# A change to a kernel

A Trainium2 kernel in raw Bass. Each change is traced through the code before it is run; then its result is given, and at the end why.

## The inputs

From the reference program:

~~~python
kernel_name = 'mk_macaron_d1_jaxref_r8_05fe4f'
~~~

The reference program's inputs, by name, type and shape:

~~~text
L0_attn_x: float32 [8, 512, 128]
L0_attn_Wq: float32 [128, 128]
L0_attn_Wk: float32 [128, 64]
L0_attn_Wv: float32 [128, 64]
L0_attn_Wo: float32 [128, 128]
L0_attn_head_scales: float32 [8]
L0_attn_head_dirs: float32 [8, 3]
L0_ffn_gate_w: float32 [16, 128]
L0_ffn_w1: float32 [16, 128, 512]
L0_ffn_w2: float32 [16, 512, 128]
~~~

## The kernel

This version passes the check below. Parts that the changes do not touch are left out, as marked.

~~~python
from contextlib import ExitStack
import numpy as np
import concourse.bass as bass
from concourse import mybir
F32 = mybir.dt.float32
BF16 = mybir.dt.bfloat16
I32 = mybir.dt.int32
ALU = mybir.AluOpType
ACT = mybir.ActivationFunctionType
X = mybir.AxisListType.X
P = 128
B, T, D = 8, 512, 128
TOKENS = B * T
TILES = TOKENS // P
TB = T // P
H, KV, HD = 8, 4, 16
G = H // KV
SINKS = 4
E, FF = 16, 512
# ... lines 20 to 23 left out
FC = FF // P
ROW = D + 4
MEAN, RSTD, WEIGHT, TOKEN = D, D + 1, D + 2, D + 3
NOWHERE = 8000.0
# ... lines 28 to 35 stand in the diff
SINK_FROM = 2
ST = TB - SINK_FROM
def constants():
    p = np.arange(P)
    q = np.arange(P)
    tabs, cols = {}, {}
    def add(name, a):
        a = np.ascontiguousarray(a, np.float32).reshape(P, -1)
        tabs[name] = a
        cols[name] = a.shape[1]
    add("ident", np.eye(P))
    inv_freq = (np.float32(1.0) / np.float32(10000.0) ** (np.arange(0, HD, 2, dtype=np.float32) / np.float32(HD))).astype(np.float32)
    pos = (np.arange(TB)[None, :] * P + p[:, None]).astype(np.float32)
    ang = (pos[:, :, None] * inv_freq[None, None, :]).astype(np.float32)
    cos, sin = np.cos(ang), np.sin(ang)
    add("cos", np.concatenate([cos, cos], -1))
    add("sin", np.concatenate([-sin, sin], -1))
    add("descend", np.broadcast_to(E - np.arange(E), (P, E)))
# ... lines 54 to 64 stand in the diff
        cols16[name] = tabs16[name].shape[1]
    addh("identb", np.eye(P))
    prev = np.where(p[None, :] > q[:, None], 0.0, MASKED)
    own = np.where(p[None, :] <= q[:, None], 0.0, MASKED)
    addh("window", np.concatenate([prev, own], 1))
    addh("turned_window", np.concatenate([prev.T, own.T], 1))
# ... lines 71 to 85 left out
class Count:
    def __init__(self, sem):
        self.sem, self.base, self.local, self.turn = sem, 0, 0, None
    def enter(self, turn, per):
        self.base, self.local, self.turn, self.per = self.value(), 0, turn, per
    def leave(self, turns):
        assert self.local == self.per, (self.sem, self.local, self.per)
        self.base, self.local, self.turn = self.base + turns * self.per, 0, None
# ... lines 94 to 99 left out
class Bank:
    def __init__(self):
        self.last = None
    def take(self, eng, i, sem, reads, wait=lambda eng, s, value: eng.wait_ge(s, value)):
        if self.last is not None:
            s, value, at = self.last
            v = value(at if isinstance(at, int) == isinstance(i, int) else i - 1)
            if not isinstance(v, int) or v > 0:
                wait(eng, s, v)
        self.last = (sem, reads, i)
# ... lines 110 to 112 left out
def macaron(nc, x, Wq, Wk, Wv, Wo, head_scales, head_dirs, gate_w, w1, w2, out):
# ... lines 114 to 127 left out
    with ctx:
        def sb(name, shape, dt=F32):
            return ctx.enter_context(nc.sbuf_tensor(name, shape, dt))
        def sem(name):
            return ctx.enter_context(nc.semaphore(name))
        cft = sb("cft", [P, cf.shape[1]])
        cht = sb("cht", [P, ch.shape[1]], BF16)
        tab = {k: cft[:, a:b] for k, (a, b) in at.items()}
        tab16 = {k: cht[:, a:b] for k, (a, b) in ath.items()}
        ident, identb = tab["ident"], tab16["identb"]
# ... lines 138 to 161 left out
        lexp = sb("lexp", [P, TB, E])
        lsum = sb("lsum", [P, TB])
        cand = sb("cand", [P, TB, E])
        first = sb("first", [P, TB])
        onehot = sb("onehot", [P, TB, E], BF16)
        place = sb("place", [P, TB, E])
        base = sb("base", [P, E])
        slot = sb("slot", [P, TB])
# ... lines 170 to 173 left out
        pay = [sb(f"pay{i}", [P, TB, ROW]) for i in range(PAYS)]
# ... lines 175 to 182 left out
        astats = sb("astats", [P, TB, 6])
        amv = sb("amv", [P, TB, 2])
        aveps = sb("aveps", [P, TB])
        arstd = sb("arstd", [P, TB])
        anbias = sb("anbias", [P, TB])
        an = sb("an", [P, TB, D])
# ... lines 189 to 193 left out
        qk = [sb(f"qk{i}", [P, TB, HEADS, RG]) for i in range(3)]
        rtmp = sb("rtmp", [P, TB, H + KV, HD])
        dprod = sb("dprod", [P, TB, H, 3])
        dsum = sb("dsum", [P, TB, H])
        dscaled = sb("dscaled", [P, TB, H])
        qkT = sb("qkT", [P, TB, 3 * P])
        qnT = [sb(f"qnT{i}", [P, G, P]) for i in range(2)]
        ksink = sb("ksink", [P, KV * SINKS])
# ... lines 202 to 211 stand in the diff
        on = sb("on", [P, D])
        oT = sb("oT", [P, P])
        sc = [ctx.enter_context(nc.psum_tensor(f"sc{i}", [P, 2, 512], F32)) for i in range(2)]
# ... lines 215 to 220 stand in the diff
        fresh_out = [sem("fresh_out0"), sem("fresh_out1")]
        x_in = [sem("x_in0"), sem("x_in1")]
        x_copied = sem("x_copied")
        x1_in = sem("x1_in")
# ... lines 225 to 243 left out
        r_rank = sem("r_rank")
        r_based = sem("r_based")
        r_slots = sem("r_slots")
        r_payx = sem("r_payx")
        scattered = [sem(f"scattered{i}") for i in range(PAYS)]
# ... lines 249 to 258 left out
        a_var = sem("a_var")
        a_rstd = sem("a_rstd")
        a_shift = sem("a_shift")
        a_xn = sem("a_xn")
# ... lines 263 to 269 left out
        a_vs = sem("a_vs")
        a_vsink = sem("a_vsink")
# ... lines 272 to 274 left out
        s_ready = sem("s_ready")
        s_maxed = sem("s_maxed")
        sink_ready = sem("sink_ready")
        nm_ready = sem("nm_ready")
# ... lines 279 to 288 stand in the diff
        u_copied = sem("u_copied")
        u_turned = sem("u_turned")
        o_normed = sem("o_normed")
        o_turned = sem("o_turned")
        o_copied = sem("o_copied")
# ... lines 294 to 296 left out
        def wait(eng, s, value):
            if not isinstance(value, int) or value > 0:
                eng.wait_ge(s, value)
# ... lines 300 to 305 left out
        def has(i, n):
            return not isinstance(i, int) or 0 <= i < n
# ... lines 308 to 332 left out
        HALVES = (range(0, TB // 2), range(TB // 2, TB))
        LAST = 2 * B - 1
# ... lines 335 to 345 left out
        def sink_tile(b, t):
            return b * ST + t - SINK_FROM
        block = ctx.enter_context(nc.Block())
        @block.sync
        def _(sp):
# ... lines 351 to 410 left out
            for b in range(B):
                wait(sp, x1_in, 16 * b)
                sp.dma_start(xall[:, TB * b:TB * (b + 1), :], x1_b[b]).then_inc(x1_in, 16)
# ... lines 414 to 422 left out
        def _(pe):
            mm, turn = nc.tensor.matmul, nc.tensor.transpose
            bank4, bank5, bank6, bank7 = Bank(), Bank(), Bank(), Bank()
            def warm(n, into=sc[1][:, 1, :]):
                for _ in range(n):
                    mm(into, identb, cht[:, 0:512], start=True, stop=True)
            pe.wait_ge(tables_in, 48)
            bank6.take(pe, 0, gw_copied, lambda i: 1)
            turn(b6[:, 0:E], gw[:, :], ident[0:E, 0:E]).then_inc(gw_turned, 1)
            def r_turn(g, i, g_of, bank, ps, normed, ts=range(TB)):
                bank.take(pe, i, r_xnT, lambda i: g_of(i) + 1)
                for t in ts:
                    pe.wait_ge(r_xn, normed + (t + 1))
                    last = turn(ps[:, P * t:P * (t + 1)], xn[:, t, :], ident)
                last.then_inc(r_turned, 1)
            def r_logit(g, i, g_of, bank, ps, ts=range(TB)):
                pe.wait_ge(r_xnT, g + 1)
                bank.take(pe, i, r_diff, lambda i: g_of(i) + 1)
                for t in ts:
                    last = mm(ps[:, E * t:E * (t + 1)], xnT[:, t, :], gwT[:, :], start=(t == ts[0]), stop=(t == ts[-1]), skip_group_check=True)
                last.then_inc(r_logits, 1)
# ... lines 444 to 450 stand in the diff
                              onehot[:, ts[0] + t:ts[0] + t + 1, :].to_broadcast([P, n - t, E]), start=False, stop=(t == n - 1), skip_group_check=True)
                last.then_inc(r_rank, 1)
            def route_step(k):
                if has(k + 1, B):
                    r_turn(k + 1, k, lambda i: i + 1, bank4, b4, (k + 1) * TB)
# ... lines 456 to 461 left out
            def experts(phase):
                g0 = PAIRS * phase
                def turn_in(p):
                    g = p + g0
                    wait(pe, e_rows, (max(g - 2, g0) if isinstance(p, int) else g - 2) * PC)
                    for c in range(PC):
                        pe.wait_ge(e_xn, g * PC + (c + 1))
                        last = turn(b4[:, P * c:P * (c + 1)] if c < 4 else b5[:, 0:P], en[:, c, :], ident)
                    last.then_inc(e_turned, 1)
# ... lines 471 to 479 left out
                def down(p, a):
# ... lines 481 to 483 left out
                    for f in range(FC):
                        pe.wait_ge(e_gelu, (g * 2 + a) * FC + f + 1)
                        last = mm(yps[a], w2s[a][:, f, :], hT[a][:, f, :], start=(f == 0), stop=(f == FC - 1))
                    last.then_inc(e_yps[a], 1)
                def turn_back(p):
# ... lines 489 to 495 left out
                    for c in range(PC):
                        last = turn(b4[:, P * c:P * (c + 1)] if c < 4 else b5[:, 0:P], yT[:, c, :], ident)
# ... lines 498 to 531 left out
            def a_turn(bb, b):
                bank6.take(pe, b, a_xnT, lambda b: b + 4)
                for t in range(TB):
                    pe.wait_ge(a_xn, bb * TB + (t + 1))
                    last = turn(b6[:, P * t:P * (t + 1)], an[:, t, :], ident)
                last.then_inc(a_turned, 1)
            def a_project(bb, b, half):
                pe.wait_ge(a_xnT, bb + 1)
                bank6.take(pe, b, a_qkv_copied, lambda b: (b + 2) * 2 + half + 1)
                for u in range(2):
                    last = mm(b6[:, 2 * D * u:2 * D * (u + 1)], anT[:, 2 * half + u, :], wqkv[:, :],
                              start=(u == 0), stop=(u == 1), skip_group_check=True)
                last.then_inc(a_qkv, 1)
            def turn_qk(n, t, bb, b, d):
                pe.wait_ge(a_bent, bb + 1)
                bank4.take(pe, b, qk_copied, lambda b: b * TB + d + 1)
                for i in range(3):
                    last = turn(b4[:, P * i:P * (i + 1)], qk[bb % 3][:, t, KV * i:KV * (i + 1), :].rearrange("p h c -> p (h c)"), ident)
                last.then_inc(qk_turned, 1)
            def turn_qn(n, t, b):
                pe.wait_ge(nm_ready, n + 1)
                bank6.take(pe, b, qn_copied, lambda b: b * TB + t + 1)
                for g in range(G):
                    last = turn(b6[:, P * g:P * (g + 1)], qk[b % 3][:, t, KV * g:KV * (g + 1), :].rearrange("p h c -> p (h c)"), ident)
                last.then_inc(qn_turned, 1)
            def masks(n, t, h, maxed):
# ... lines 558 to 560 left out
                for jj in range(2):
                    bank = sc[h][:, jj, :].rearrange("p (b g q) -> p b g q", b=2, g=G)
                    mm(bank[:, lo:], identb, table[:, lo:].unsqueeze(2).to_broadcast([P, 2 - lo, G, P]),
                       start=True, stop=False, skip_group_check=True)
            def score(t, j, g):
                lo = 0 if t else P
                rows_j = slice(RG * j, RG * j + HD)
                bank = sc[j // 2][:, j % 2, :].rearrange("p (g k) -> p g k", g=G)
# ... lines 569 to 571 left out
            def turned_score(t, j, kb):
                rows_j = slice(RG * j, RG * j + HD + 1)
                bank = sc[j // 2][:, j % 2, :].rearrange("p (b g q) -> p b g q", b=2, g=G)
                return mm(bank[:, kb], qkT[rows_j, t - 1 + kb, G * P:], qnT[t % 2][rows_j], start=False, stop=(kb == 1), skip_group_check=True)
            def both_scores(c, tc, k, t, h):
                fresh_half, old_half = has(c, TILES), has(k, TILES)
                if old_half:
                    pe.wait_ge(qn_copied, k + 1)
# ... lines 580 to 585 left out
                for i in range(2):
# ... lines 587 to 591 left out
                    for jj in range(2):
                        if old_half and (i or t):
                            last_t = turned_score(t, 2 * (1 - h) + jj, i)
                            if i and jj:
# ... lines 596 to 614 stand in the diff
                wait(pe, u_copied, n)
                wait(pe, o_normed, n)
                pe.wait_ge(st_exp, n * 2 + 2)
                first = 0 if t else 1
                for kb in range(first, 2):
                    for j in range(KV):
                        last = mm(b5[2 * HD * j:2 * HD * (j + 1), 0:G * P], vaug[:, t - 1 + kb, j, :],
                                  probs[t % 2][:, j, kb].rearrange("p g q -> p (g q)"),
                                  start=(kb == first), stop=(t < SINK_FROM and kb == 1), skip_group_check=True)
# ... lines 624 to 641 stand in the diff
                mm(b7[:, 0:D], oT[:, :], wo[:, :], start=True, stop=True).then_inc(wo_ready, 1)
            def step(b):
                for t in range(TB):
                    k = b * TB + t
                    c, d, e, f = k + 1, k + 2, k - 1, k - 2
                    tc, td, te = (t + 1) % TB, (t + 2) % TB, (t - 1) % TB
                    be, bd = b + (t - 1) // TB, b + (t + 2) // TB
                    both_scores(c, tc, k - 1, te, 0)
                    if has(k, TILES):
                        turn_qn(k, t, b)
                    if has(f, TILES):
# ... lines 653 to 687 stand in the diff
                r_logit(full, B, lambda i: full, bank7, b7)
                turn_sums(TILES - 2)
                values(TILES - 1, TB - 1)
                sink_product(TB - 1, B - 1)
# ... lines 692 to 712 left out
            bank4.drain(pe, 0)
            bank6.drain(pe, 0)
            bank7.drain(pe, 0)
            experts(1)
        @block.scalar
        def _(act):
            act.wait_ge(gw_turned, 1)
            nc.scalar.copy(gwT[:, :], b6[:, 0:E]).then_inc(gw_copied, 1)
            def normalise(n0, dst, r, nb, done, which=range(TB)):
                for t in which:
                    nc.scalar.activation(dst[:, t, :], tiles(n0 + t, 1).rearrange("p a d -> p (a d)"), ACT.Identity,
                                         scale=r[:, t:t + 1], bias=nb[:, t:t + 1]).then_inc(done, 1)
# ... lines 725 to 727 left out
            def r_copy(g, ps=b4, ts=range(TB)):
                act.wait_ge(r_turned, g + 1)
                wait(act, r_logits, min(g, LAST))
                nc.scalar.copy(xnT[:, ts[0]:ts[-1] + 1].rearrange("p t c -> p (t c)"), ps[:, P * ts[0]:P * (ts[-1] + 1)]).then_inc(r_xnT, 1)
            def r_exps(g, ts=range(TB)):
                act.wait_ge(r_diff, g + 1)
                some = slice(ts[0], ts[-1] + 1)
# ... lines 735 to 750 left out
            def experts(phase):
# ... lines 752 to 759 left out
                def y_copy(p, a):
# ... lines 761 to 763 left out
                    nc.scalar.copy(yT[:, :, HALF * a:HALF * (a + 1)], yps[a].rearrange("p (c q) -> p c q", c=PC)).then_inc(e_yT[a], 1)
# ... lines 765 to 775 left out
            act.wait_ge(sinks_cleared, 1)
            def a_norm_wait(bb):
                wait_apart(act, a_turned, bb)
                wait_apart(act, a_shift, bb + 1)
            def qkv_copy(bb, half):
                act.wait_ge(a_qkv, bb * 2 + half + 1)
                wait(act, a_roped, bb * 2)
                ps = b6[:, :].rearrange("p (u h d) -> p u h d", u=2, d=HD)
                nc.scalar.copy(qkv[:, 2 * half:2 * half + 2], ps[:, :, 0:H + KV])
                nc.scalar.copy(vall[:, bass.ds(bb * TB + 2 * half, 2)].rearrange("p u k d -> p u (k d)"),
                               b6[:, :].rearrange("p (u c) -> p u c", u=2)[:, :, D + KV * HD:]).then_inc(a_qkv_copied, 1)
            def sums_copy(f):
# ... lines 788 to 802 stand in the diff
            def qn_copy(k, t):
                act.wait_ge(qn_turned, k + 1)
                nc.scalar.copy(qnT[t % 2][:].rearrange("p g q -> p (g q)"), b6[:, 0:G * P]).then_inc(qn_copied, 1)
            def exps(k, t, h):
                act.wait_ge(st_ready, k * 2 + h + 1)
                wait(act, pv_ready, k - 1)
                if t:
                    nc.scalar.activation(probs[t % 2][:, 2 * h:2 * h + 2].rearrange("p j b g q -> p j (b g q)"),
                                         sc[h][:], ACT.Exp).then_inc(st_exp, 1)
# ... lines 812 to 822 stand in the diff
                nc.scalar.copy(anT[:].rearrange("p t c -> p (t c)"), b6[:, :]).then_inc(a_xnT, 1)
# ... lines 824 to 840 stand in the diff
                        r_norm_wait(b - 1 + B)
# ... lines 842 to 867 stand in the diff
                exps(TILES - 1, TB - 1, 1)
                r_exps(LAST - 1)
                r_pay(B - 2)
                r_norm_wait(LAST)
                normalise((B - 1) * TB, xn, rstd[1], nbias, r_xn, HALVES[0])
                out_copy(TILES - 2)
                r_copy(LAST, turned, HALVES[0])
# ... lines 875 to 878 left out
                r_norm_wait(LAST + 1)
# ... lines 880 to 888 left out
        def _(dve):
            v = nc.vector
            chain = Count(vec_chain)
            def link(ins, wait=wait):
                ins.then_inc(vec_chain, 1)
                wait(dve, vec_chain, chain.up())
            def mark(ins):
                ins.then_inc(vec_chain, 1)
                return chain.up()
            def need(value):
                wait(dve, vec_chain, value)
            def fresh_ranks():
                v.tensor_copy(base[:, :], tab["base"])
                link(v.tensor_copy(tok_now[:, :], tab["token"]))
            def means(n0, st, m, ve, done, ts=range(TB)):
                some = slice(ts[0], ts[-1] + 1)
                for t in ts:
                    ins = v.bn_stats(st[:, t, :], tiles(n0 + t, 1).rearrange("p a d -> p (a d)"))
                link(ins, wait_apart)
                for t in ts:
                    ins = v.bn_aggr(m[:, t, :], st[:, t, :])
                link(ins)
                v.tensor_scalar(ve[:, some], m[:, some, 1], EPS, None, ALU.add).then_inc(done, 1)
            def shift(m, r, nb, done, ts=range(TB)):
                some = slice(ts[0], ts[-1] + 1)
                v.scalar_tensor_tensor(nb[:, some], m[:, some, 0], -1.0, r[:, some], ALU.mult, ALU.mult).then_inc(done, 1)
            def r_shift_of(g, s, ts=range(TB)):
                dve.wait_ge(r_rstd, g + 1)
                wait(dve, r_xn, min(g, LAST) * TB)
                shift(mv[s], rstd[s], nbias, r_shift, ts)
            def r_route(g, s, n, before, ps, ts=range(TB)):
                n_ts, some = len(ts), slice(ts[0], ts[-1] + 1)
# ... lines 921 to 924 left out
                v.tensor_tensor(ldiff[:, some], logits, lmax[:, some].unsqueeze(2).to_broadcast([P, n_ts, E]), ALU.subtract).then_inc(r_diff, 1)
                dve.wait_ge(r_diff, g + 1)
                candidates = mark(v.scalar_tensor_tensor(cand[:, some], ldiff[:, some], 0.0, tab["descend"].unsqueeze(1).to_broadcast([P, n_ts, E]), ALU.is_equal, ALU.mult))
                need(candidates)
                chosen = mark(v.tensor_reduce(first[:, some], cand[:, some], X, ALU.max))
                need(chosen)
                v.tensor_tensor(onehot[:, some], cand[:, some], first[:, some].unsqueeze(2).to_broadcast([P, n_ts, E]), ALU.is_equal).then_inc(r_onehot, 1)
                wait(dve, scattered[s], before)
                v.tensor_copy(pay[s][:, some, MEAN], mv[n][:, some, 0])
# ... lines 934 to 959 stand in the diff
            r_means(0)
            dve.wait_ge(tables_in, 48)
            fresh_ranks()
            r_shift_of(0, 0)
# ... lines 964 to 978 left out
            def experts(phase):
                g0 = PAIRS * phase
                def norm(p):
# ... lines 982 to 984 left out
                    for c in range(PC):
                        r = rows[:, bass.ds(p, 1), c, :].rearrange("p a w -> p (a w)")
                        v.tensor_scalar(en[:, c, :], r[:, 0:D], r[:, MEAN:MEAN + 1], r[:, RSTD:RSTD + 1], ALU.subtract, ALU.mult).then_inc(e_xn, 1)
                def copy_in(p):
# ... lines 989 to 992 left out
                    v.tensor_copy(enT[:, 4, :], b5[:, 0:P]).then_inc(e_xT, 1)
                def add_back(p, u, before):
# ... lines 995 to 999 left out
                    for c in range(PC):
                        v.scalar_tensor_tensor(yrow[u][:, c, :], b4[:, P * c:P * (c + 1)] if c < 4 else b5[:, 0:P],
                                               r[:, c, WEIGHT:WEIGHT + 1], r[:, c, 0:D], ALU.mult, ALU.add).then_inc(e_rows, 1)
# ... lines 1003 to 1012 left out
            v.tensor_scalar(hs4[:], hs[:, :].rearrange("p (j g) -> p g j", g=G), 1.0 / SCALE, None, ALU.mult).then_inc(weights_scaled, 1)
            dve.wait_ge(weights_scaled, 1)
            fresh_ranks()
            def maxima(n, t, h):
                wait_apart(dve, s_ready, n * 2 + h + 1)
                if not h:
                    wait(dve, nm_ready, n)
                lo = 0 if t else P
                table = tab16["window1" if t == 1 else "window"]
                for i in range(H // 2):
                    jj, g = i // G, i % G
                    head = KV * g + 2 * h + jj
# ... lines 1025 to 1031 stand in the diff
                if t >= SINK_FROM:
                    dve.wait_ge(sink_ready, sink_tile(b, t) + 1)
                    link(v.tensor_reduce(nsink[:, :], sinks, X, ALU.max, negate=True))
# ... lines 1035 to 1048 stand in the diff
                q3 = qk[bb % 3][:, :, 0:H, 0:3]
                d4 = dirs[:].unsqueeze(1).to_broadcast([P, TB, H, 3])
                link(v.tensor_tensor(dprod[:], q3, d4, ALU.mult))
                link(v.tensor_reduce(dsum[:], dprod[:], X, ALU.add))
                link(v.tensor_tensor(dscaled[:], dsum[:], hs4[:].rearrange("p g j -> p (g j)").unsqueeze(1).to_broadcast([P, TB, H]), ALU.mult))
                link(v.tensor_tensor(dprod[:], dscaled[:].unsqueeze(3).to_broadcast([P, TB, H, 3]), d4, ALU.mult))
                v.tensor_tensor(q3, q3, dprod[:], ALU.add).then_inc(a_bent, 1)
            def add(n):
                dve.wait_ge(wo_ready, n + 1)
                xf = tiles(n, 1).rearrange("p a d -> p (a d)")
                v.tensor_tensor(xf, b7[:, 0:D], xf, ALU.add).then_inc(x_added, 1)
            def output(n):
                dve.wait_ge(u_turned, n + 1)
                o5 = b5[:, G * P:2 * G * P].rearrange("p (g j u d) -> p g j u d", g=G, u=2, d=HD)
                link(v.reciprocal(rden[:], o5[:, :, :, 1, 0]))
                wait(dve, o_turned, n)
                v.tensor_tensor(on[:, :].rearrange("p (j g d) -> p g j d", g=G, d=HD), o5[:, :, :, 0],
                                rden[:].unsqueeze(3).to_broadcast([P, G, KV, HD]), ALU.mult).then_inc(o_normed, 1)
            def r_means_half(h):
# ... lines 1068 to 1113 stand in the diff
                        add(f)
                if b == B - 1:
                    r_means_half(0)
            def closing():
# ... lines 1118 to 1124 left out
                r_route(LAST, (B - 1) % PAYS, 1, scattered_of(B - 1)[1], logits, ts=HALVES[0])
                add(TILES - 1)
                r_means_half(1)
                r_place(LAST, (B - 1) % PAYS, ranks, HALVES[0])
# ... lines 1129 to 1134 stand in the diff
            experts(1)
        @block.gpsimd
        def _(pool):
            gp = nc.gpsimd
            chain = Count(pool_chain)
            def link(ins):
                ins.then_inc(pool_chain, 1)
                pool.wait_ge(pool_chain, chain.up())
            gp.memset(fresh[:, :, 0:TOKEN], 0.0).then_inc(fresh_made, 1)
# ... lines 1144 to 1156 stand in the diff
            def rstds_of_two(g):
                pool.wait_ge(r_var, g + 2)
                gp.tensor_tensor(rstd_b[:, g:g + 2], veps_b[:, g:g + 2], nhalf[:], ALU.pow).then_inc(r_rstd, 2)
            def scatter(g, s, phase, which=range(TB)):
                wait_apart(pool, r_slots, g + 1)
                wait_apart(pool, r_payx, g + 1)
                for t in which:
                    gp.indirect_dma_start(out=slots_d[phase], out_offset=bass.IndirectOffsetOnAxis(ap=slot_i[s][:, t:t + 1], axis=0),
                                          in_=pay[s][:, t, :], in_offset=None, bounds_check=E * CAP - 1, oob_is_err=False).then_inc(scattered[s], 16)
# ... lines 1166 to 1185 left out
            def rope(bb, u):
                wait(pool, a_bent, bb)
                wait(pool, qn_turned, (bb - 2) * TB)
                if not u or bb:
                    pool.wait_ge(a_qkv_copied, bb * 2 + u + 1)
                    rotate(gp, link, u, bb)
            def step(b):
                for t in range(TB):
                    k = b * TB + t
                    d = k + 2
                    if t < 3 and 0 <= b - 3:
                        scatter(b - 3 + B, (b - 3) % PAYS, 1, (t + 1,))
                    if t == 3 and isinstance(b, int) and b == 1:
# ... lines 1199 to 1206 stand in the diff
                    if t == 2 and has(b + 2, B):
                        wait(pool, nm_ready, k + 2)
                        rope(b + 2, 1)
                    if t == 3 and has(b - 2, B):
                        scatter(b - 2 + B, (b - 2) % PAYS, 1, (0,) if b < B - 1 else range(TB))
                    if has(d, TILES):
                        pool.wait_ge(a_qkv_copied, (b + (t + 2) // TB) * 2 + 2)
                        wait(pool, pv_ready, k)
                        gp.tensor_copy(vaug[:, (t + 2) % TB, :, 0:HD], vall[:, bass.ds(d, 1)].rearrange("p a k d -> p (a k) d")).then_inc(v_copied, 1)
            def rstds_of_half(h):
                ts = HALVES[h]
                pool.wait_ge(r_var, LAST + h + 1)
                gp.tensor_tensor(rstd[1][:, ts[0]:ts[-1] + 1], veps[1][:, ts[0]:ts[-1] + 1], nhalf[:, 0, ts[0]:ts[-1] + 1], ALU.pow).then_inc(r_rstd, 1)
            def closing():
                rstds_of_half(0)
                scatter(LAST - 1, (B - 2) % PAYS, 1, (0, 1, 2))
                rstds_of_half(1)
# ... lines 1224 to 1229 stand in the diff
            pool.wait_ge(out_written, 16 * B)
            experts(1)
_INS = ["L0_attn_x", "L0_attn_Wq", "L0_attn_Wk", "L0_attn_Wv", "L0_attn_Wo", "L0_attn_head_scales", "L0_attn_head_dirs",
        "L0_ffn_gate_w", "L0_ffn_w1", "L0_ffn_w2"]
# ... lines 1234 to 1248 left out
~~~

## The check

Each version is built for the chip and then run in the instruction-level simulator with its race detector on. The run must end, and the outputs must be finite and agree with the reference within bounds. A version can fail by a data race, a semaphore race, a deadlock, NaN or inf, wrong values, a read of memory that it has not written, or a refusal by the build. The simulator fills memory that was never written with NaN and refuses most reads of bytes that still belong to an earlier tile.

## Change 1, to the kernel above

~~~diff
--- before.py
+++ after.py
@@ -28,8 +28,6 @@
 EPS = 1e-5
 SCALE = 0.25
 MASKED = -1e30
-SG = 32
-SR = G * SG
 PAYS = 4
 RG = P // KV
 HEADS = H + KV
@@ -54,11 +52,12 @@
     add("base", np.broadcast_to(np.arange(E) * CAP - 1, (P, E)))
     add("token", np.arange(TB)[None, :] * P + p[:, None])
     row = np.arange(P)[:, None]
-    sink_of = np.where(np.arange(SR) % SG < KV * SINKS, np.arange(SR) % SINKS, -1)
-    own_kv = (row % SG // SINKS) == np.arange(KV)[None, :]
+    sink_of = np.where(p % RG < SINKS, p % RG, -1)
+    own_kv = (row // RG == np.arange(KV)[None, :]) & (row % RG < SINKS)
     add("own_kv", np.broadcast_to(own_kv[:, :, None], (P, KV, 2 * HD)))
     add("repeat", sink_of[None, :] == row)
     add("sink_rows", np.repeat((row // RG == np.arange(KV)[None, :]) & (row % RG < HD), SINKS, 1))
+    add("sink_rows1", np.repeat((row // RG == np.arange(KV)[None, :]) & (row % RG <= HD), SINKS, 1))
     tabs16, cols16 = {}, {}
     def addh(name, a):
         tabs16[name] = np.ascontiguousarray(a, np.float32).reshape(P, -1)
@@ -202,10 +201,9 @@
         mx = sb("mx", [P, H])
         junk = sb("junk", [P, H, 2 * P], BF16)
         nsink = sb("nsink", [P, H])
-        psd = sb("psd", [P, H, SINKS])
-        psk = [sb(f"psk{i}", [P, G, SG]) for i in range(2)]
-        pskT = [sb(f"pskT{i}", [SR, G, P]) for i in range(2)]
-        vsink = sb("vsink", [SR, P])
+        ksinkb = sb("ksinkb", [P, KV, RG])
+        psT = [sb(f"psT{i}", [P, G * P]) for i in range(2)]
+        vsink = [sb(f"vsink{i}", [P, P]) for i in range(2)]
         probs = [sb(f"probs{i}", [P, KV, 2, G, P]) for i in range(2)]
         ou = sb("ou", [P, G, P])
         rden = sb("rden", [P, G, KV])
@@ -215,6 +213,7 @@
         b4, b5, b6, b7 = (ctx.enter_context(nc.psum_tensor(f"b{i}", [P, 512], F32)) for i in (4, 5, 6, 7))
         hid = [sc[0][:, 0, 0:CAP], sc[0][:, 1, 0:CAP], sc[1][:, 0, 0:CAP], sc[1][:, 1, 0:CAP]]
         yps = [b6[:, 0:CAP], b7[:, 0:CAP]]
+        b7s = b7[:, 2 * D:2 * D + H * SINKS]
         tables_in = sem("tables_in")
         weights_in = sem("weights_in")
         fresh_made = sem("fresh_made")
@@ -279,10 +278,8 @@
         qn_turned = sem("qn_turned")
         qn_copied = sem("qn_copied")
         sinks_cleared = sem("sinks_cleared")
-        ps_diff = sem("ps_diff")
+        ps_ready = sem("ps_ready")
         ps_exp = sem("ps_exp")
-        ps_turned = sem("ps_turned")
-        ps_copied = sem("ps_copied")
         st_ready = sem("st_ready")
         st_exp = sem("st_exp")
         pv_ready = sem("pv_ready")
@@ -444,7 +441,8 @@
             def r_ranks(g, i, g_of, bank, ps, ts=range(TB)):
                 n = len(ts)
                 pe.wait_ge(r_onehot, g + 1)
-                bank.take(pe, i, r_based, lambda i: g_of(i) + 1)
+                if bank is not None:
+                    bank.take(pe, i, r_based, lambda i: g_of(i) + 1)
                 mm(ps[:, 0:n * E], tab16["upto"], onehot[:, ts[0]:ts[0] + n].rearrange("p t e -> p (t e)"), start=True, stop=False, skip_group_check=True)
                 for t in range(n):
                     last = mm(ps[:, E * (t + 1):E * (n + 1)].rearrange("p (t e) -> p t e", e=E), tab16["ones"],
@@ -596,19 +594,19 @@
                                 last_t.then_inc(st_ready, 1)
             def sink_scores(t, b):
                 pe.wait_ge(a_ksink, b + 1)
-                bank7.take(pe, b, ps_diff, lambda b: sink_tile(b, t) + 1)
+                bank7.take(pe, b, nm_ready, lambda b: b * TB + t + 1)
                 for g in range(G):
-                    last = mm(b7[:, KV * SINKS * g:KV * SINKS * (g + 1)], qkT[:, t, P * g:P * (g + 1)], ksink[:, :],
+                    last = mm(b7s[:, KV * SINKS * g:KV * SINKS * (g + 1)], qkT[:, t, P * g:P * (g + 1)], ksink[:, :],
                               start=(g == 0), stop=(g == G - 1), skip_group_check=True)
                 last.then_inc(sink_ready, 1)
-            def turn_sinks(t, b):
-                pe.wait_ge(ps_exp, sink_tile(b, t) + 1)
-                bank6.take(pe, b, ps_copied, lambda b: sink_tile(b, t) + 1)
-                turn(b6[0:SR, 0:P], psk[t % 2][:].rearrange("p g r -> p (g r)"), ident).then_inc(ps_turned, 1)
+            def turned_sinks(k, t, b):
+                pe.wait_ge(qn_copied, k + 1)
+                bank4.take(pe, b, ps_exp, lambda b: sink_tile(b, t) + 1)
+                mm(b4[:, 0:G * P], ksinkb[:, :, :].rearrange("p j s -> p (j s)"), qnT[t % 2][:].rearrange("p g q -> p (g q)"), start=True, stop=True).then_inc(ps_ready, 1)
             def sink_values(b):
-                bank7.take(pe, b, a_vsink, lambda b: b + 1, wait_apart)
+                bank7.take(pe, b, a_vsink, lambda b: b + 1)
                 pe.wait_ge(v_copied, b * TB + 1)
-                mm(b7[0:SR, 0:P], tab["repeat"][0:SINKS, :],
+                mm(b7[:, 0:P], tab["repeat"][0:SINKS, :],
                    vaug[0:SINKS, 0].rearrange("p j c -> p (j c)"), start=True, stop=True).then_inc(a_vs, 1)
             def values(n, t):
                 pe.wait_ge(v_copied, n + 1)
@@ -624,18 +622,21 @@
                 if t < SINK_FROM:
                     last.then_inc(pv_ready, 1)
             def sink_product(t, bb):
-                pe.wait_ge(ps_copied, sink_tile(bb, t) + 1)
+                pe.wait_ge(ps_exp, sink_tile(bb, t) + 1)
                 pe.wait_ge(a_vsink, bb + 1)
-                mm(b5[:, 0:G * P], vsink[:, :], pskT[t % 2][:].rearrange("r g q -> r (g q)"), start=False, stop=True, skip_group_check=True).then_inc(pv_ready, 1)
+                mm(b5[:, 0:G * P], vsink[bb % 2][:, :], psT[t % 2][:, :], start=False, stop=True, skip_group_check=True).then_inc(pv_ready, 1)
             def turn_sums(n):
                 pe.wait_ge(u_copied, n + 1)
                 for g in range(G):
                     last = turn(b5[:, P * (G + g):P * (G + g + 1)], ou[:, g, :], ident)
                 last.then_inc(u_turned, 1)
-            def turn_out(n, b, d):
+            def turn_out(n, b, d, t=0):
                 pe.wait_ge(o_normed, n + 1)
-                bank4.take(pe, b, o_copied, lambda b: b * TB + d + 1)
-                turn(b4[:, 0:P], on[:, :], ident).then_inc(o_turned, 1)
+                if t >= SINK_FROM:
+                    pe.wait_ge(o_copied, n)
+                else:
+                    bank4.take(pe, b, o_copied, lambda b: b * TB + d + 1)
+                turn(b4[:, 3 * P:4 * P], on[:, :], ident).then_inc(o_turned, 1)
             def project(n, b, d):
                 pe.wait_ge(o_copied, n + 1)
                 bank7.take(pe, b, x_added, lambda b: b * TB + d + 1)
@@ -653,35 +654,35 @@
                         turn_sums(f)
                     if has(d, TILES):
                         turn_qk(d, td, bd, b, t + 2)
-                    if t == 1 and has(b, B):
+                    if t == 0 and has(b, B):
                         sink_values(b)
                     if has(c, TILES) and tc >= SINK_FROM:
                         sink_scores(tc, b)
+                    if t == 1 and has(b - 2, B):
+                        r_ranks(b - 2 + B, b, None, None, b7)
                     both_scores(c, tc, k, t, 1)
                     if has(k, TILES) and t >= SINK_FROM:
-                        turn_sinks(t, b)
+                        turned_sinks(k, t, b)
+                    if has(f, TILES):
+                        turn_out(f, b, t - 2, t)
                     if has(e, TILES):
                         values(e, te)
+                    if t == 2 and has(b + 3, B):
+                        a_turn(b + 3, b)
+                        if b < -1:
+                            warm(2 if b == -3 else 5)
                     if t == 0 and has(b - 2, B):
                         r_logit(b - 2 + B, b, lambda i: i - 2 + B, bank7, b7)
-                    if has(f, TILES):
-                        turn_out(f, b, t - 2)
-                    if t == 2 and has(b - 2, B):
-                        r_ranks(b - 2 + B, b, lambda i: i - 2 + B, bank7, b7)
+                    if t < 2 and has(b + 2, B):
+                        a_project(b + 2, b, t)
+                        if t == 1 and b == -2:
+                            warm(5)
                     if has(e, TILES) and te >= SINK_FROM:
                         sink_product(te, be)
+                    if has(f, TILES):
+                        project(f, b, t - 2)
                     if t == 3 and has(b - 1, B):
                         r_turn(b - 1 + B, b, lambda i: i - 1 + B, bank4, b4, (b - 1 + B) * TB)
-                    if has(f, TILES):
-                        project(f, b, t - 2)
-                    if t == 3 and has(b + 3, B):
-                        a_turn(b + 3, b)
-                        if isinstance(b, int) and b < -1:
-                            warm(2 if b == -3 else 5)
-                    if t < 2 and has(b + 2, B):
-                        a_project(b + 2, b, t)
-                        if t == 1 and isinstance(b, int) and b == -2:
-                            warm(5)
             def closing():
                 full, late = LAST - 1, (LAST, LAST + 1)
                 both_scores(TILES, 0, TILES - 1, TB - 1, 0)
@@ -788,15 +789,10 @@
                 act.wait_ge(pv_ready, f + 1)
                 wait(act, u_turned, f)
                 nc.scalar.copy(ou[:].rearrange("p g q -> p (g q)"), b5[:, 0:G * P]).then_inc(u_copied, 1)
-            def sinks_copy(k, t, b):
-                act.wait_ge(ps_turned, sink_tile(b, t) + 1)
-                wait(act, pv_ready, k - 1)
-                nc.scalar.copy(pskT[t % 2][0:SG, 0, :], b6[0:SG, 0:P])
-                nc.scalar.copy(pskT[t % 2][SG:SR, 1, :], b6[SG:SR, 0:P]).then_inc(ps_copied, 1)
             def out_copy(f):
                 act.wait_ge(o_turned, f + 1)
                 wait(act, wo_ready, f)
-                nc.scalar.copy(oT[:, :], b4[:, 0:P]).then_inc(o_copied, 1)
+                nc.scalar.copy(oT[:, :], b4[:, 3 * P:4 * P]).then_inc(o_copied, 1)
             def qk_copy(d, td):
                 act.wait_ge(qk_turned, d + 1)
                 nc.scalar.copy(qkT[:, td, :], b4[:, 0:3 * P]).then_inc(qk_copied, 1)
@@ -812,11 +808,10 @@
                 else:
                     nc.scalar.activation(probs[0][:, 2 * h:2 * h + 2, 1].rearrange("p j g q -> p j (g q)"),
                                          sc[h][:, :, G * P:2 * G * P], ACT.Exp).then_inc(st_exp, 1)
-            def sink_exps(tc, b):
-                act.wait_ge(ps_diff, sink_tile(b, tc) + 1)
-                wait(act, ps_turned, sink_tile(b, tc) - 1)
-                nc.scalar.activation(psk[tc % 2][:, :, 0:KV * SINKS],
-                                     psd[:].rearrange("p (g k) s -> p g (k s)", g=G), ACT.Exp).then_inc(ps_exp, 1)
+            def sink_exps(k, t, b):
+                act.wait_ge(ps_ready, sink_tile(b, t) + 1)
+                wait(act, pv_ready, k - 1)
+                nc.scalar.activation(psT[t % 2][:, :], b4[:, 0:G * P], ACT.Exp).then_inc(ps_exp, 1)
             def anT_copy(bb):
                 act.wait_ge(a_turned, bb + 1)
                 wait(act, a_qkv, bb * 2)
@@ -824,17 +819,19 @@
             def step(b):
                 for t in range(TB):
                     k = b * TB + t
-                    c, d, e, f = k + 1, k + 2, k - 1, k - 2
-                    tc, td, te = (t + 1) % TB, (t + 2) % TB, (t - 1) % TB
+                    d, e, f = k + 2, k - 1, k - 2
+                    td, te = (t + 2) % TB, (t - 1) % TB
                     if has(f, TILES):
                         sums_copy(f)
+                    if t == 0 and has(b - 2, B):
+                        r_copy(b - 2 + B)
                     if has(e, TILES):
                         exps(e, te, 1)
                     if has(k, TILES):
                         qn_copy(k, t)
                     if has(d, TILES):
                         qk_copy(d, td)
-                    if t == 2 and has(b + 3, B):
+                    if t == 1 and has(b + 3, B) and b > -2:
                         a_norm_wait(b + 3)
                         normalise((b + 3) * TB, an, arstd, anbias, a_xn, (0, 1))
                     if t == 3 and has(b - 1, B):
@@ -842,26 +839,24 @@
                         normalise((b - 1) * TB, xn, rstd[0], nbias, r_xn, (0, 1))
                     if has(k, TILES):
                         exps(k, t, 0)
-                    if has(k, TILES) and t >= SINK_FROM:
-                        sinks_copy(k, t, b)
                     if has(f, TILES):
                         out_copy(f)
+                    if has(k, TILES) and t >= SINK_FROM:
+                        sink_exps(k, t, b)
+                    if t == 2 and has(b + 3, B):
+                        anT_copy(b + 3)
+                    if t < 2 and has(b + 2, B):
+                        qkv_copy(b + 2, t)
+                    if t == 1 and has(b + 3, B):
+                        if b <= -2:
+                            a_norm_wait(b + 3)
+                            normalise((b + 3) * TB, an, arstd, anbias, a_xn, (0, 1))
+                        normalise((b + 3) * TB, an, arstd, anbias, a_xn, (2, 3))
                     if t == 3 and has(b - 1, B):
                         normalise((b - 1) * TB, xn, rstd[0], nbias, r_xn, (2, 3))
                     if t == 0 and has(b - 2, B):
                         r_exps(b - 2 + B)
-                    if t == 3 and has(b + 3, B):
-                        anT_copy(b + 3)
-                    if t == 2 and has(b + 3, B):
-                        normalise((b + 3) * TB, an, arstd, anbias, a_xn, (2, 3))
-                    if has(c, TILES) and tc >= SINK_FROM:
-                        sink_exps(tc, b)
-                    if t == 0 and has(b - 2, B):
                         r_pay(b - 2)
-                    if t == 3 and has(b - 1, B):
-                        r_copy(b - 1 + B)
-                    if t < 2 and has(b + 2, B):
-                        qkv_copy(b + 2, t)
             def closing():
                 turned = sc[1][:, 0, :]
                 sums_copy(TILES - 2)
@@ -934,26 +929,29 @@
                 v.tensor_copy(pay[s][:, some, RSTD], rstd[n][:, some])
                 v.tensor_copy(pay[s][:, some, TOKEN], tok_now[:, some])
                 v.tensor_scalar(tok_now[:, some], tok_now[:, some], float(T), None, ALU.add)
-            def r_place(g, s, ps=b7, ts=range(TB)):
+            def r_places(g, ps=b7, ts=range(TB)):
                 n_ts, some = len(ts), slice(ts[0], ts[-1] + 1)
+                dve.wait_ge(r_rank, g + 1)
+                link(v.tensor_tensor(place[:, some], ps[:, 0:n_ts * E].rearrange("p (t e) -> p t e", e=E),
+                                     base[:, :].unsqueeze(1).to_broadcast([P, n_ts, E]), ALU.add))
+                v.tensor_tensor(base[:, :], ps[:, n_ts * E:(n_ts + 1) * E], base[:, :], ALU.add).then_inc(r_based, 1)
+            def r_slot(g, s, ts=range(TB)):
+                some = slice(ts[0], ts[-1] + 1)
+                v.tensor_tensor(place[:, some], place[:, some], onehot[:, some], ALU.mult)
                 dve.wait_ge(r_exp, g + 1)
-                mark(v.tensor_reduce(lsum[:, some], lexp[:, some], X, ALU.add))
-                dve.wait_ge(r_rank, g + 1)
-                placed = mark(v.tensor_tensor(place[:, some], ps[:, 0:n_ts * E].rearrange("p (t e) -> p t e", e=E),
-                                              base[:, :].unsqueeze(1).to_broadcast([P, n_ts, E]), ALU.add))
+                summed = mark(v.tensor_reduce(lsum[:, some], lexp[:, some], X, ALU.add))
                 v.tensor_scalar(limit[:, some], first[:, some], -float(CAP), float((E + 1) * CAP), ALU.mult, ALU.add)
-                need(placed)
-                own = mark(v.tensor_tensor(place[:, some], place[:, some], onehot[:, some], ALU.mult))
-                v.tensor_tensor(base[:, :], ps[:, n_ts * E:(n_ts + 1) * E], base[:, :], ALU.add).then_inc(r_based, 1)
+                need(summed)
+                slotted = mark(v.tensor_reduce(slot[:, some], place[:, some], X, ALU.add))
                 doubled = mark(v.tensor_scalar(lsum[:, some], lsum[:, some], 2.0, None, ALU.mult))
-                need(own)
-                slotted = mark(v.tensor_reduce(slot[:, some], place[:, some], X, ALU.add))
-                need(doubled)
-                v.reciprocal(pay[s][:, some, WEIGHT], lsum[:, some])
                 need(slotted)
                 link(v.tensor_tensor(valid[:, some], slot[:, some], limit[:, some], ALU.is_lt))
+                v.reciprocal(pay[s][:, some, WEIGHT], lsum[:, some])
                 link(v.scalar_tensor_tensor(slot[:, some], slot[:, some], NOWHERE, valid[:, some], ALU.subtract, ALU.mult))
                 v.tensor_scalar(slot_i[s][:, some], slot[:, some], NOWHERE, None, ALU.add).then_inc(r_slots, 1)
+            def r_place(g, s, ps=b7, ts=range(TB)):
+                r_places(g, ps, ts)
+                r_slot(g, s, ts)
             def r_means(k):
                 dve.wait_ge(x_in[k % 2], 16 * (k // 2 + 1))
                 means(k * TB, stats, mv[k], veps[k], r_var)
@@ -1025,7 +1023,7 @@
                     ins = v.tensor_tensor_reduce(junk[:, head, lo:], sc[h][:, jj, 2 * P * g + lo:2 * P * (g + 1)], table[:, lo:],
                                                  scale=1.0, scalar=MASKED, op0=ALU.add, op1=ALU.max, accum_out=mx[:, head:head + 1])
                 ins.then_inc(s_maxed, 1)
-            sinks = b7[:, 0:H * SINKS].rearrange("p (h s) -> p h s", s=SINKS)
+            sinks = b7s.rearrange("p (h s) -> p h s", s=SINKS)
             def least(n, t, b):
                 dve.wait_ge(s_maxed, n * 2 + 2)
                 nm = qk[b % 3][:, t, 0:H, HD]
@@ -1035,14 +1033,13 @@
                     v.scalar_tensor_tensor(nm, mx[:, :], -1.0, nsink[:, :], ALU.mult, ALU.min).then_inc(nm_ready, 1)
                 else:
                     v.tensor_scalar(nm, mx[:, :], -1.0, None, ALU.mult).then_inc(nm_ready, 1)
-            def sink_diff(n, t, b):
-                dve.wait_ge(nm_ready, n + 1)
-                wait(dve, ps_exp, sink_tile(b, t))
-                v.tensor_tensor(psd[:], sinks, qk[b % 3][:, t, 0:H, HD:HD + 1].to_broadcast([P, H, SINKS]), ALU.add).then_inc(ps_diff, 1)
             def sink_keys(b):
                 dve.wait_ge(qk_copied, b * TB + 1)
                 wait(dve, sink_ready, b * ST)
-                v.tensor_tensor(ksink[:, :].rearrange("p (j s) -> p j s", s=SINKS), qkT[:, 0, G * P:G * P + SINKS].unsqueeze(1).to_broadcast([P, KV, SINKS]),
+                wait(dve, ps_ready, b * ST)
+                k0 = qkT[:, 0, G * P:G * P + SINKS].unsqueeze(1).to_broadcast([P, KV, SINKS])
+                v.tensor_tensor(ksinkb[:, :, 0:SINKS], k0, tab["sink_rows1"].rearrange("p (j s) -> p j s", s=SINKS), ALU.mult)
+                v.tensor_tensor(ksink[:, :].rearrange("p (j s) -> p j s", s=SINKS), k0,
                                 tab["sink_rows"].rearrange("p (j s) -> p j s", s=SINKS), ALU.mult).then_inc(a_ksink, 1)
             def bend(bb):
                 dve.wait_ge(a_roped, bb * 2 + 2)
@@ -1068,46 +1065,49 @@
                 dve.wait_ge(x_added, (B - 1) * TB + HALVES[h][-1] + 1)
                 dve.wait_ge(r_xn, LAST * TB)
                 means((B - 1) * TB, stats, mv[1], veps[1], r_var, HALVES[h])
+            def a_means(bb):
+                dve.wait_ge(x1_in, (bb + 1) * 16)
+                wait(dve, a_xn, bb * TB)
+                means(bb * TB, astats, amv, aveps, a_var)
+            def sink_rows_of(b):
+                dve.wait_ge(a_vs, b + 1)
+                wait(dve, pv_ready, (b - 1) * TB)
+                v.tensor_tensor(vsink[b % 2][:, :], b7[:, 0:P], tab["own_kv"], ALU.mult).then_inc(a_vsink, 1)
             def step(b):
                 for t in range(TB):
                     k = b * TB + t
                     c, f = k + 1, k - 2
-                    if t == 2 and has(b + 3, B):
+                    tc = (t + 1) % TB
+                    if t == 0 and has(b + 3, B):
                         dve.wait_ge(a_rstd, b + 4)
                         shift(amv, arstd, anbias, a_shift)
-                    if t == 1 and has(b, B):
-                        dve.wait_ge(a_vs, b + 1)
-                        wait(dve, pv_ready, b * TB)
-                        v.tensor_tensor(vsink[:, :], b7[0:SR, 0:P], tab["own_kv"][0:SR, :], ALU.mult).then_inc(a_vsink, 1)
-                    tc = (t + 1) % TB
                     if has(c, TILES):
                         maxima(c, tc, 0)
-                    if t == 3 and has(b - 1, B):
-                        r_shift_of(b - 1 + B, 0)
                     if t == 3 and b == -2:
                         dve.wait_ge(a_qkv_copied, 2)
                         rotate(v, link, 1, 0)
                     if has(f, TILES):
                         output(f)
+                    if t == 0 and has(b, B):
+                        sink_rows_of(b)
+                        sink_keys(b)
+                    if t == 1 and has(b - 2, B):
+                        r_places(b - 2 + B)
+                    if t == 3 and has(b - 1, B):
+                        r_shift_of(b - 1 + B, 0)
                     if t == 3 and has(b + 2, B):
                         bend(b + 2)
-                    if t == 0 and has(b, B):
-                        sink_keys(b)
                     if t == 2 and has(b - 1, B):
                         dve.wait_ge(x_added, b * TB)
                         dve.wait_ge(r_xn, (b - 1 + B) * TB)
                         means((b - 1) * TB, stats, mv[0], veps[0], r_var)
-                    if t == 1 and has(b + 3, B):
-                        dve.wait_ge(x1_in, (b + 4) * 16)
-                        wait(dve, a_xn, (b + 3) * TB)
-                        means((b + 3) * TB, astats, amv, aveps, a_var)
                     if has(c, TILES):
                         maxima(c, tc, 1)
                         least(c, tc, b + (t + 1) // TB)
-                        if tc >= SINK_FROM:
-                            sink_diff(c, tc, b)
-                    if t == 2 and has(b - 2, B):
-                        r_place(b - 2 + B, (b - 2) % PAYS)
+                    if t == 1 and has(b - 2, B):
+                        r_slot(b - 2 + B, (b - 2) % PAYS)
+                    if t == 3 and has(b + 4, B):
+                        a_means(b + 4)
                     if t == 0 and has(b - 2, B):
                         r_route(b - 2 + B, (b - 2) % PAYS, 0, scattered_of(b - 2)[1], b7)
                     if has(f, TILES):
@@ -1129,6 +1129,7 @@
                 r_shift_of(LAST + 1, 1, HALVES[1])
                 r_route(LAST + 1, (B - 1) % PAYS, 1, scattered_of(B - 1)[1], logits, ts=HALVES[1])
                 r_place(LAST + 1, (B - 1) % PAYS, ranks, HALVES[1])
+            a_means(0)
             for b in range(-3, B):
                 step(b)
             closing()
@@ -1144,13 +1145,10 @@
             gp.memset(fresh[:, :, TOKEN], NOWHERE).then_inc(fresh_made, 1)
             link(gp.memset(nhalf[:], -0.5))
             gp.memset(vaug[:, :, :, HD:2 * HD], 1.0)
-            for i in range(2):
-                gp.memset(psk[i][:], 0.0)
-            gp.memset(pskT[0][:], 0.0)
             for i in range(3):
                 link(gp.memset(qk[i][:, :, :, HD:], 0.0))
                 link(gp.memset(qk[i][:, :, H:, HD:HD + 1], 1.0))
-            gp.memset(pskT[1][:], 0.0).then_inc(sinks_cleared, 1)
+            gp.memset(ksinkb[:], 0.0).then_inc(sinks_cleared, 1)
             def rstds(g, ve, r, var, done):
                 pool.wait_ge(var, g + 1)
                 gp.tensor_tensor(r[:, :], ve[:, :], nhalf[:, 0], ALU.pow).then_inc(done, 1)
@@ -1199,8 +1197,8 @@
                         pool.wait_ge(fresh_out[1], 16 * PAIRS)
                     if t == 2 and has(b - 1, B):
                         rstds(b - 1 + B, veps[0], rstd[0], r_var, r_rstd)
-                    if t == 1 and has(b + 3, B):
-                        rstds(b + 3, aveps, arstd, a_var, a_rstd)
+                    if t == 3 and has(b + 4, B):
+                        rstds(b + 4, aveps, arstd, a_var, a_rstd)
                     if t == 1 and has(b + 2, B):
                         wait(pool, nm_ready, k + 2)
                         rope(b + 2, 0)
@@ -1224,6 +1222,7 @@
                 scatter(LAST - 1, (B - 2) % PAYS, 1, (3,))
                 for h in range(2):
                     scatter(LAST + h, (B - 1) % PAYS, 1, HALVES[h])
+            rstds(0, aveps, arstd, a_var, a_rstd)
             for b in range(-3, B):
                 step(b)
             closing()
~~~

### Trace

1. Hunks in order.
- Constants: SG/SR go. `sink_of` and `own_kv` span 128 rows in RG=32 groups. `sink_rows1` is new.
- Buffers: psd, psk, pskT and the old vsink go. ksinkb, psT[2] and vsink[2] come. `b7s` is b7 columns 256..287.
- Semaphores: ps_diff, ps_turned and ps_copied go; ps_ready comes.
- PE: `r_ranks` may skip its bank take. `turned_sinks` writes b4 0:256. `turn_out` moves to b4 384:512. The step order changes: r_ranks at t=1, a_turn at t=2, sink_values at t=0.
- ACT: sinks_copy goes and sink_exps reads b4. r_copy moves from t=3 of b to t=0 of the next b. The a-normalise, anT_copy and qkv_copy move.
- DVE: r_place splits into r_places and r_slot. a_means runs one batch earlier, and `sink_rows_of` is new.
- Pool: the memsets change, and rstds for the attention path runs one batch earlier.

2. New sink operands. ksinkb is [P,4,32], flattened to 128 columns, and is the stationary operand. qnT[t%2] flattened gives 256 moving columns, so the output is b4[:,0:256] in one bank. ksinkb columns beyond SINKS are zeroed by `gp.memset(ksinkb[:], 0.0)` with sinks_cleared. Rows outside the sinks then score 0 and exponentiate to 1, and `own_kv` zeroes the matching vsink rows. Row HD of each group carries 1 on the key side and the negated maximum on the query side, and `sink_rows1` keeps it with `<= HD`. The values hold.

3. Is b7 safe when r_ranks takes no bank? At t=1 sink_scores (tc=2) comes directly before it, and its `bank7.take` waits for the previous x_added, so earlier readers are finished. r_ranks then writes columns 0:80. Could DVE be reading b7s meanwhile? DVE at t=1 runs r_places, with `dve.wait_ge(r_rank, g + 1)`, before `least` reads sinks. The later project takes bank7 on nm_ready, which DVE raises after both reads of r_places. The start flag clears bits only, so b7s data stays. Closed.

4. For b4, turn_out then waits `o_copied, n` only. On ACT, `out_copy(f)` stands before `sink_exps(k, t, b)` and waits o_turned f+1, so turn_out has completed before either ACT read begins. The next bank4 taker waits ps_exp, which follows out_copy on ACT. At k=2 (b=0, t=2), f=0 and both calls exist. At t=3 f=1, likewise. Closed by the ACT order.

5. vsink reuse. sink_rows_of(b) writes vsink[b%2] after pv_ready (b-1)*TB, which covers all products of batch b-2. For b=2 that is pv_ready >= 4, so batch 0 is finished. ksinkb is rewritten after `ps_ready, b * ST`. Both hold.

6. Attention norms. For b=-3: a_means(0) and rstds(0) run before the loop; shift at t=0 gives a_shift 1; normalise(0) follows at t=1; a_turn(0) at t=2; anT_copy(0) at t=2; a_project(0) at b=-2, t=0,1. For b=-2, rstds(1) was issued at b=-3, t=3. A middle trip, b=2, normalises batch 5 from rstds(5) issued at b=1, t=3. has(b+4, B) ends at b=3, with batch 7. No wait lacks a producer here.

7. The r_copy move, by trips. PE keeps `if t == 3 and has(b - 1, B): r_turn(b - 1 + B, ...)`. With B=8, b=1..7 gives g=8..14. Before, ACT at t=3 ran r_copy(b-1+B) on the same b, also g=8..14. After, ACT runs `if t == 0 and has(b - 2, B): r_copy(b - 2 + B)`, so b=2..7 gives g=8..13. The first trip is fine: r_turn(8) at b=1, t=3, r_copy(8) at b=2, t=0, and turn_qk's bank take on r_xnT is met because ACT's r_copy precedes qk_copy. On the middle trip b=5, g=11 follows r_turn(11) of b=4.

8. Last trip: who copies g=14? That needs b=8, and `range(-3, B)` ends at 7. Could closing do it? ACT closing in the new version is: turned, `sums_copy(TILES - 2)`, then, at old line 868 directly after the hunk's end at 867, `exps(TILES - 1, TB - 1, 1)`, `r_exps(LAST - 1)`, `r_pay(B - 2)`, `r_norm_wait(LAST)`, normalise, `out_copy(TILES - 2)`, `r_copy(LAST, turned, HALVES[0])`. LAST is 15. No line is left out between these and none is r_copy(14). Old closing needed none.

9. Following the consequence. PE closing runs both_scores, then `r_logit(full, B, ...)` with full=14, whose first line is `pe.wait_ge(r_xnT, g + 1)`, that is 15. Increments by then: 8 from g=0..7 (consistent with r_logit(8) waiting for 9) plus 6 from g=8..13, total 14. PE stops.

10. Could a later ACT instruction supply the fifteenth? ACT reaches `act.wait_ge(r_diff, g + 1)` in r_exps(14), needing 15, while r_diff comes from routing the logits PE never makes. Even past that, `r_copy(LAST, ...)` waits r_turned >= 16, whereas r_turn has been issued 15 times (g=0..14) and PE, halted at r_logit, issues no more. The left-out lines of r_route and the closings cannot alter this: they follow the stalled points or do not increment r_xnT, whose printed producer is ACT's r_copy. The circle is PE on r_xnT, ACT on r_diff, DVE on PE's logits.

11. Ranking. The r_ranks bypass and the shared b4 bank are the riskiest races; both close through DVE and ACT order. Values hold up to the last batch. The missing copy for g=14 stops every schedule at the start of closing. The forecast is a hang, with PE at semaphore value 14 of 15.

Verdict before the run: it deadlocks (chance of passing: 3 in 100).

### Result

The version deadlocked.

~~~text
DeadlockException: Deadlock detected!
simulate(): machine quiescent with 16 timeline(s) still parked — deadlock:
  core 0 I-211: parked on SemWait { wait: SyncWait { sync_type: semaphore, id: 185, ant_name: Some("x_added"), wait_mode: sem_ge_imm, wait_value: Some(32), wait_reg: None }, receive_overhead_ns: 0 }
  core 0 I-2962: parked on SemWait { wait: SyncWait { sync_type: semaphore, id: 125, ant_name: Some("r_xnT"), wait_mode: sem_ge_imm, wait_value: Some(15), wait_reg: None }, receive_overhead_ns: 12 }
  core 0 I-4281: parked on SemWait { wait: SyncWait { sync_type: semaphore, id: 127, ant_name: Some("r_diff"), wait_mode: sem_ge_imm, wait_value: Some(15), wait_reg: None }, receive_overhead_ns: 8 }
  core 0 I-6528: parked on SemWait { wait: SyncWait { sync_type: semaphore, id: 126, ant_name: Some("r_logits"), wait_mode: sem_ge_imm, wait_value: Some(15), wait_reg: None }, receive_overhead_ns: 7 }
[cut]
~~~

## Trying a fix

Steps 8 to 10 already found this: `r_copy(14)` moved to b=8, which `range(-3, B)` never reaches. I-2962 is PE's `r_logit(full, ...)` wait for `r_xnT` 15, and I-4281 is ACT in `r_exps(LAST - 1)` waiting for `r_diff` 15. The printed message is cut. ACT's closing must supply that copy.

~~~diff
--- before.py
+++ after.py
@@ -861,4 +861,5 @@
                 turned = sc[1][:, 0, :]
                 sums_copy(TILES - 2)
+                r_copy(LAST - 1)
                 exps(TILES - 1, TB - 1, 1)
                 r_exps(LAST - 1)
~~~

The copy stands where a trip b=8 would put it, after `sums_copy` and before `exps`. PE issued `r_turn(14)` at b=7, t=3, and `r_logits` 14 comes from that trip's t=0, so both waits of `r_copy(LAST - 1)` can be met. It raises `r_xnT` to 15, and the next bank4 taker already waits for that count. The remaining risk is a race or a wait hidden until now in the closings' left-out lines or the new b4 and b7 sharing. Chance of passing: 86 in 100.

The patched version passed the check.

The patched version passed, so the missing copy was the whole of what stopped the run, and the closings' left-out lines bring no further wait or race that the check finds; it was not run on a chip. The patch cures the fault: it supplies the data of g=14 and the increment. It gives up no part of the change. The hunks that share b4 and b7 were not tested alone.

## Why change 1 failed

A wait passes only once its semaphore has reached the count that it names, as `wait_ge` in the code says. Before the change, PE's turn and ACT's copy of one batch stood in the same trip at `t == 3`, so the loop's end could not part them. A chip would hang too: the wait is unsatisfiable on every schedule, and the Trainium skill's page "Debugging Trainium Hangs" names such waits as a cause.

The trace in hindsight. The forecast was right. Steps 7 to 9 decided it and hold: the moved copy covers g=8..13, and closing had no copy of 14. Step 10 named ACT's wait on `r_diff` and DVE's on PE's logits; the message shows a wait for each, `r_diff` 15 and `r_logits` 15, although the line of the second is not printed. The first eight increments rest partly on left-out lines and were inferred in step 9; the park at 15 agrees. Steps 3 to 5 closed the orders on b7, b4, vsink and ksinkb. The patched version passes with those lines unchanged, so the race detector raises none of them; on a chip they were not run.

To carry over. When a per-batch call moves to another trip of a loop, list its first and last index before and after the move, and check that the code around the loop makes every call that fell off either end and is still needed.
